# Adjacency-product GNN kernel: the point in each column block where the vector engine turns y into the stationary operand for the second product

A Trainium2 kernel in raw Bass, reviewed for correctness before it was run.

## The reference

~~~python
import numpy as np
import jax
import jax.numpy as jnp
def _softmax(x, axis=-1):
    return jax.nn.softmax(x, axis=axis)
def _gelu(x):
    return jax.nn.gelu(x, approximate=True)
def _silu(x):
    return jax.nn.silu(x)
def _sigmoid(x):
    return jax.nn.sigmoid(x)
def _layernorm(x, axis=-1, eps=1e-05):
    m = jnp.mean(x, axis=axis, keepdims=True)
    v = jnp.var(x, axis=axis, keepdims=True)
    return (x - m) / jnp.sqrt(v + eps)
def _scatter_add(tgt, idx, src, axis=0):
    return tgt.at[idx].add(src)
def _segment_sum(src, seg, n):
    return jax.ops.segment_sum(src, seg, n)
kernel_name = 'mk_adj_resnorm_d2_adj_r2_4a912c'
def setup_inputs(seed: int=0):
    np.random.seed(seed)
    _w = jnp.asarray
    def _rec_inputs():
        import jax
        import jax.numpy as jnp
        _gk = jax.random.key(seed)
        x = 0.0001732 + 1 * jax.random.normal(jax.random.fold_in(_gk, 1), (5120, 64), jnp.float32)
        _a = jax.random.bernoulli(jax.random.fold_in(_gk, 2), 0.003125, (5120, 5120))
        _a = jnp.logical_or(_a, jnp.swapaxes(_a, -1, -2))
        _a = jnp.logical_or(_a, jnp.eye(5120, dtype=bool))
        _af = _a.astype(jnp.float32)
        _af = _af * jax.random.uniform(jax.random.fold_in(_gk, 3), (5120, 5120), jnp.float32, 0.05, 0.02)
        adj = _af
        return (x, adj)
    x, adj = _rec_inputs()
    def _L0_gnn_setup():
        import jax, jax.numpy as jnp
        import numpy as np
        N_USERS = 2048
        N_ITEMS = 3072
        EMB = 64
        LN_EPS = 1e-05
        key = jax.random.key(seed)
        ks = jax.random.split(key, 10)
        N = N_USERS + N_ITEMS
        ego = jax.random.normal(ks[0], (N, EMB), jnp.float32)
        adj = (jax.random.uniform(ks[1], (N, N), jnp.float32) < 0.01).astype(jnp.float32) * 0.02
        xav = float(np.sqrt(6.0 / (EMB + EMB)))
        W_u = jax.random.uniform(ks[2], (EMB, EMB), jnp.float32, -xav, xav)
        W_i = jax.random.uniform(ks[3], (EMB, EMB), jnp.float32, -xav, xav)
        diag_u = jax.random.uniform(ks[4], (N_USERS,), jnp.float32, 0.99, 1.01)
        diag_i = jax.random.uniform(ks[5], (N_ITEMS,), jnp.float32, 0.99, 1.01)
        par_u = jax.random.uniform(ks[6], (2,), jnp.float32, 0.0, 0.99)
        par_i = jax.random.uniform(ks[7], (2,), jnp.float32, 0.0, 0.99)
        ln_gamma = jnp.ones((EMB,), jnp.float32)
        ln_beta = jnp.zeros((EMB,), jnp.float32)
        return {'ego_embeddings': ego, 'adj': adj, 'W_u': W_u, 'diag_u': diag_u, 'par_u': par_u, 'W_i': W_i, 'diag_i': diag_i, 'par_i': par_i, 'ln_gamma': ln_gamma, 'ln_beta': ln_beta}
    _L0_gnn_all = _L0_gnn_setup()
    _L0_gnn_in = {k: v for k, v in _L0_gnn_all.items() if k in ('W_u', 'diag_u', 'par_u', 'W_i', 'diag_i', 'par_i', 'ln_gamma', 'ln_beta')}
    del _L0_gnn_all
    def _L1_gnn_setup():
        import jax, jax.numpy as jnp
        import numpy as np
        N, D, H = (8192, 64, 128)
        GAIN = 0.2
        key = jax.random.key(seed)
        ks = jax.random.split(key, 6)
        X = jax.random.normal(ks[0], (N, D), dtype=jnp.float32)
        t = jax.random.uniform(ks[1], (1,), dtype=jnp.float32)
        Wt = jax.random.uniform(ks[2], (N, N), dtype=jnp.float32)
        B = GAIN * jnp.eye(D, dtype=jnp.float32) + 0.01 * jax.random.normal(ks[3], (D, D), dtype=jnp.float32)
        W1 = jax.random.normal(ks[4], (D + 1, H), dtype=jnp.float32) * (1.0 / np.sqrt(D + 1))
        b1 = jnp.zeros((H,), dtype=jnp.float32)
        W2 = jax.random.normal(ks[5], (H, D), dtype=jnp.float32) * (1.0 / np.sqrt(H))
        b2 = jnp.zeros((D,), dtype=jnp.float32)
        return {'X': X, 't': t, 'Wt': Wt, 'B': B, 'W1': W1, 'b1': b1, 'W2': W2, 'b2': b2}
    _L1_gnn_all = _L1_gnn_setup()
    _L1_gnn_in = {k: v for k, v in _L1_gnn_all.items() if k in ('t', 'B', 'W1', 'b1', 'W2', 'b2')}
    del _L1_gnn_all
    return {'x': x, 'adj': adj, 'L0_gnn_W_u': _L0_gnn_in['W_u'], 'L0_gnn_diag_u': _L0_gnn_in['diag_u'], 'L0_gnn_par_u': _L0_gnn_in['par_u'], 'L0_gnn_W_i': _L0_gnn_in['W_i'], 'L0_gnn_diag_i': _L0_gnn_in['diag_i'], 'L0_gnn_par_i': _L0_gnn_in['par_i'], 'L0_gnn_ln_gamma': _L0_gnn_in['ln_gamma'], 'L0_gnn_ln_beta': _L0_gnn_in['ln_beta'], 'L1_gnn_t': _L1_gnn_in['t'], 'L1_gnn_B': _L1_gnn_in['B'], 'L1_gnn_W1': _L1_gnn_in['W1'], 'L1_gnn_b1': _L1_gnn_in['b1'], 'L1_gnn_W2': _L1_gnn_in['W2'], 'L1_gnn_b2': _L1_gnn_in['b2']}
def reference(x, adj, L0_gnn_W_u, L0_gnn_diag_u, L0_gnn_par_u, L0_gnn_W_i, L0_gnn_diag_i, L0_gnn_par_i, L0_gnn_ln_gamma, L0_gnn_ln_beta, L1_gnn_t, L1_gnn_B, L1_gnn_W1, L1_gnn_b1, L1_gnn_W2, L1_gnn_b2):
    import jax
    import jax.numpy as jnp
    def _L0_gnn_ref(ego_embeddings, adj, W_u, diag_u, par_u, W_i, diag_i, par_i, ln_gamma, ln_beta):
        import jax, jax.numpy as jnp
        import numpy as np
        N_USERS = 2048
        N_ITEMS = 3072
        EMB = 64
        LN_EPS = 1e-05
        nu = diag_u.shape[0]
        res = ego_embeddings
        ego_u = ego_embeddings[:nu]
        ego_i = ego_embeddings[nu:]
        u = par_u[0] * par_u[1] * (diag_u[:, None] * ego_u @ W_u) + ego_u
        i = par_i[0] * par_i[1] * (diag_i[:, None] * ego_i @ W_i) + ego_i
        e = jnp.concatenate([u, i], axis=0)
        h = adj @ (adj.T @ e)
        mu = jnp.mean(h, axis=-1, keepdims=True)
        var = jnp.var(h, axis=-1, keepdims=True)
        out = (h - mu) * jax.lax.rsqrt(var + LN_EPS) * ln_gamma + ln_beta + res
        return out
    def _L1_gnn_ref(X, t, Wt, B, W1, b1, W2, b2):
        import jax, jax.numpy as jnp
        import numpy as np
        N, D, H = (8192, 64, 128)
        GAIN = 0.2
        n = X.shape[0]
        tcol = jnp.broadcast_to(t.reshape(1, 1), (n, 1))
        h = jnp.tanh(jnp.concatenate([X, tcol], axis=1) @ W1 + b1)
        u_intra = h @ W2 + b2
        XB = X @ B.T
        u_comm = Wt @ XB - jnp.sum(Wt, axis=1, keepdims=True) * XB
        return u_intra + u_comm
    x = _layernorm(x + _L0_gnn_ref(x, adj, L0_gnn_W_u, L0_gnn_diag_u, L0_gnn_par_u, L0_gnn_W_i, L0_gnn_diag_i, L0_gnn_par_i, L0_gnn_ln_gamma, L0_gnn_ln_beta), axis=-1)
    x = _layernorm(x + _L1_gnn_ref(x, L1_gnn_t, adj, L1_gnn_B, L1_gnn_W1, L1_gnn_b1, L1_gnn_W2, L1_gnn_b2), axis=-1)
    return x
_drawn_inputs = setup_inputs
def setup_inputs(seed=0):
    import zlib
    import numpy as np
    out = dict(_drawn_inputs(seed))
    spreads = {'L0_gnn_ln_gamma': (1.0, 0.2),
     'L0_gnn_ln_beta': (0.0, 0.1),
     'L1_gnn_b1': (0.0, 0.1),
     'L1_gnn_b2': (0.0, 0.1)}
    factors = {'L0_gnn_diag_u': 8.0, 'L0_gnn_W_i': 5.295, 'L0_gnn_diag_i': 8.0}
    for name, (base, spread) in spreads.items():
        noise = np.random.default_rng([zlib.crc32(name.encode()), seed]).standard_normal(out[name].shape)
        drawn = base * np.exp(spread * noise) if base else spread * noise
        out[name] = jnp.asarray(drawn.astype(out[name].dtype))
    for name, factor in factors.items():
        out[name] = (out[name] * factor).astype(out[name].dtype)
    return out
~~~

## The kernel before

This version passed the check below.

~~~python
from contextlib import ExitStack
import concourse.bass as bass
from concourse import mybir
F32 = mybir.dt.float32
F32R = mybir.dt.float32r
ALU = mybir.AluOpType
ACT = mybir.ActivationFunctionType
AX = mybir.AxisListType
P = 128
D = 64
N = 5120
T = N // P
H = 128
USERS = 2048
LN_EPS = 1e-5
W = 256
NB = N // W
CH = W // P
G = 4
NG = T // G
RAW = 5
U = G // 2
NU = T // U
NAT = 5
DOUBLE = [NG - 1, NG - 2, 0]
P2_AFTER = {1: [0, 1], **{2 * g - 1: [g] for g in range(2, NG - 2)}, NU - 3: [NG - 2], NU - 1: [NG - 1]}
ADD_AFTER = {4: [0], 5: [1], **{2 * g + 3: [g] for g in range(2, NG - 2)}}
ADD_LATE_AFTER = {1: [NG - 2], 3: [NG - 1]}
MAKE_Y_AFTER = 3
X_PARTS = [G, 3 * G, 6 * G, T]
ROUNDS = NG + 4
PIECES = 4
PW = N // PIECES
KP = PW // P
STAGE = 5
TB = 4
LAG = 3
FOLD = 832
SUM_AFTER = [1, 3, 6, 8]
EPI_AT = [*range(4, 10, 2), *range(12, 22, 2), 36]
BANK_YT, BANK_Y = 0, 1
BANK_T = 2
BANK_P2 = 6
BANK_OUT = 1
BANK_ACC = 6
BANK_XST, BANK_E = 6, 7
BANK_H = 2
BANK_X1T, BANK_HID, BANK_Z, BANK_U = 4, 5, 0, 1
def build(nc, x, adj, W_u, diag_u, par_u, W_i, diag_i, par_i, ln_gamma, ln_beta, t, B, W1, b1, W2, b2, out):
    ctx = ExitStack()
    with ctx:
        def sb(name, shape, dt=F32, scope=ctx):
            return scope.enter_context(nc.sbuf_tensor(name, shape, dt))
        def sem(name):
            return ctx.enter_context(nc.semaphore(name))
        ps = ctx.enter_context(nc.psum_tensor("ps", [P, 8, 512], F32))
        ident = sb("ident", [P, P])
        ident_r = sb("ident_r", [P, P], F32R)
        X = sb("X", [P, T, D])
        stat = sb("stat", [P, T, 2 * D], F32R)
        hT = sb("hT", [P, N])
        diag = sb("diag", [P, T])
        wu = sb("wu", [D, D])
        wi = sb("wi", [D, D])
        pars = sb("pars", [P, 4])
        pp = sb("pp", [P, 2])
        gam = sb("gam", [P, D])
        bet = sb("bet", [P, D])
        b2r = sb("b2r", [P, D])
        diag_rows = sb("diag_rows", [T, P])
        Bs = sb("Bs", [D, D])
        BTs = sb("BTs", [D, D])
        w1 = sb("w1", [D, H])
        w1t = sb("w1t", [P, 1])
        b1c = sb("b1c", [P, 1])
        tc = sb("tc", [P, 1])
        hbias = sb("hbias", [P, 1])
        w2 = sb("w2", [H, D])
        minus_half = sb("minus_half", [P, G])
        add_halves = sb("add_halves", [P, D])
        centre = sb("centre", [P, 2, D])
        hid = sb("hid", [P, G * P])
        dump = hT[:, 0:G * (PW - FOLD)].rearrange("p (r c) -> p r c", r=G)
        accT = sb("accT", [P, G * P])
        with ExitStack() as first:
            AT = sb("AT", [P, NG + len(DOUBLE), 2, CH, G * P], F32R, first)
            raw = sb("raw", [P, RAW, G, W], scope=first)
            nat_hi = sb("nat_hi", [P, NAT, U, W], F32R, first)
            nat_lo = sb("nat_lo", [P, NAT, U, W], F32R, first)
            yT = sb("yT", [P, W], scope=first)
            ystat = sb("ystat", [P, CH, 2 * D], F32R, first)
        xs = hT[:, 0:2 * G * D].rearrange("p (s t d) -> p s t d", s=2, d=D)
        ef = hT[:, 2 * G * D:3 * G * D]
        xsT = hT[0:D, 3 * G * D:3 * G * D + G * P]
        SCRATCH = 3 * G * D + G * P
        with ExitStack() as second:
            raw2 = sb("raw2", [P, PIECES, G, PW], scope=second)
            s_hi = sb("s_hi", [P, STAGE, G * P], F32R, second)
            s_lo = sb("s_lo", [P, STAGE, G * P], F32R, second)
            Z = sb("Z", [P, T, D], scope=second)
            R = sb("R", [P, T, D], scope=second)
            a = sb("a", [P, 2, G, D], scope=second)
            sq = sb("sq", [P, 2, G, D + 1], scope=second)
            sums = sb("sums", [P, G], scope=second)
            sqsum = sb("sqsum", [P, 2, G], scope=second)
            rstd = sb("rstd", [P, 2, G], scope=second)
            x1 = sb("x1", [P, 2, G, D], scope=second)
            xT = sb("xT", [D, G * P], scope=second)
            f1 = sb("f1", [P, G, FOLD // 2], scope=second)
            rsp = sb("rsp", [P, T, 2 * PIECES], scope=second)
            rst = sb("rst", [P, G], scope=second)
            o = sb("o", [P, G, D], scope=second)
            oz = sb("oz", [P, G, D], scope=second)
            osq = sb("osq", [P, G, D + 1], scope=second)
            ost = sb("ost", [P, 3, G], scope=second)
        e_consts_in, consts_in = sem("e_consts_in"), sem("consts_in")
        x_in = [sem(f"x_in{i}") for i in range(len(X_PARTS))]
        diag_turned, diag_made, B_turned, BT_made = sem("diag_turned"), sem("diag_made"), sem("B_turned"), sem("BT_made")
        raw_in = [sem(f"raw_in{s}") for s in range(RAW)]
        id_zero, id_made, id_round = sem("id_zero"), sem("id_made"), sem("id_round")
        pp_made, hb_made = sem("pp_made"), sem("hb_made")
        xs_made, xs_turned, xsT_copied, e_mm, e_made = (sem(n) for n in ("xs_made", "xs_turned", "xsT_copied", "e_mm", "e_made"))
        e_sum, e_hi = sem("e_sum"), sem("e_hi")
        x_doubled, base_made = sem("x_doubled"), sem("base_made")
        hT_zeroed, scratch_zeroed = sem("hT_zeroed"), sem("scratch_zeroed")
        hi_ready = sem("hi_ready")
        lo_dve, lo_pool = sem("lo_dve"), sem("lo_pool")
        t_done, at_ready = sem("t_done"), sem("at_ready")
        p1_done, yT_copied, y_turned = sem("p1_done"), sem("yT_copied"), sem("y_turned")
        y_hi, y_ready = sem("y_hi"), sem("y_ready")
        p2_done, h_added = sem("p2_done"), sem("h_added")
        add_made, centre_made, eps_set = sem("add_made"), sem("centre_made"), sem("eps_set")
        h_centred, sq1_made, sq1_summed, rstd1_ready, h_scaled = (
            sem(n) for n in ("h_centred", "sq1_made", "sq1_summed", "rstd1_ready", "h_scaled"))
        sq2_made, sq2_summed, rstd2_ready = sem("sq2_made"), sem("sq2_summed"), sem("rstd2_ready")
        a_ready, a_summed, a_centred, x1_ready = (sem(n) for n in ("a_ready", "a_summed", "a_centred", "x1_ready"))
        half_made, orstd_ready = sem("half_made"), sem("orstd_ready")
        x1_turned, xT_copied, z_mm, hid_mm, hid_made, u_mm = (sem(n) for n in ("x1_turned", "xT_copied", "z_mm", "hid_mm", "hid_made", "u_mm"))
        x1b_made, z_copied, z_hi, z_ready, r_ready = (sem(n) for n in ("x1b_made", "z_copied", "z_hi", "z_ready", "r_ready"))
        raw2_in = [sem(f"raw2_in{c}") for c in range(PIECES)]
        t2_done, hi2_ready, lo2_ready, p3_done = sem("t2_done"), sem("hi2_ready"), sem("lo2_ready"), sem("p3_done")
        turned, fold1, fold2, fold3, fold_summed = (sem(n) for n in ("turned", "fold1", "fold2", "fold3", "fold_summed"))
        act_summed = sem("act_summed")
        acc_copied, o_turned, epi_link = sem("acc_copied"), sem("o_turned"), sem("epi_link")
        stored = sem("stored")
        adj_cols = adj.rearrange("(g r p) c -> p g r c", r=G, p=P)
        out_v = out.rearrange("(t p) d -> p t d", p=P)
        x_v = x.rearrange("(t p) d -> p t d", p=P)
        UT = USERS // P
        E_CONSTS, CONSTS = 7, 8
        RSTD_SCALE = float(D) ** 0.5
        EPI = len(EPI_AT)
        def slot_of(J, g):
            if g in DOUBLE:
                return g + (NG + DOUBLE.index(g) - g) * (J % 2)
            return g
        def acc(m):
            if isinstance(m, int):
                return ps[:, BANK_ACC + m % 2, :]
            return ps[:, bass.ds(m % 2 + BANK_ACC, 1), :].rearrange("p a c -> p (a c)")
        block = ctx.enter_context(nc.Block())
        @block.sync
        def _(sp):
            def load_x(i):
                tiles = slice(X_PARTS[i - 1] if i else 0, X_PARTS[i])
                sp.dma_start(X[:, tiles, :], x_v[:, tiles, :]).then_inc(x_in[i], 16)
            def load_consts():
                with nc.allow_non_contiguous_dma("small constants, once"):
                    for dst, src in (
                        (gam[:, :], ln_gamma.partition_broadcast(P)),
                        (b2r[:, :], b2.partition_broadcast(P)),
                        (Bs[:, :], B),
                        (w1[:, :], W1[0:D, :]),
                        (w1t[:, :], W1[D:D + 1, :].rearrange("a h -> h a")),
                        (b1c[:, :], b1.rearrange("(h a) -> h a", a=1)),
                        (tc[:, :], t.partition_broadcast(P)),
                        (w2[:, :], W2),
                    ):
                        sp.dma_start(dst, src).then_inc(consts_in, 16)
            def load_block(J, peeled):
                first_col = J * W if peeled else sp.snap(J * W)
                for g in range(NG):
                    if peeled and 1 <= g < len(X_PARTS):
                        load_x(g)
                    if peeled and g == RAW:
                        load_consts()
                    s = g % RAW
                    if not peeled or g >= RAW:
                        done = G // U * (NG * J + g - RAW + 1)
                        sp.wait_ge(lo_dve, done)
                        sp.wait_ge(lo_pool, done)
                    sp.dma_start(raw[:, s, :, :], adj_cols[:, g, :, bass.ds(first_col, W)]).then_inc(raw_in[s], 16)
            load_x(0)
            with nc.allow_non_contiguous_dma("small constants, once"):
                sp.dma_start(wu[:, :], W_u).then_inc(e_consts_in, 16)
                sp.dma_start(wi[:, :], W_i).then_inc(e_consts_in, 16)
                sp.dma_start(pars[:, 0:2], par_u.partition_broadcast(P)).then_inc(e_consts_in, 16)
            load_block(0, True)
            with sp.Fori(1, NB) as J:
                load_block(J, False)
            def load_piece(m, c):
                sp.dma_start(raw2[:, c, :, :], adj_cols[:, m, :, c * PW:(c + 1) * PW]).then_inc(raw2_in[c], 16)
            def store(m):
                first_tile = sp.snap(m * G) if not isinstance(m, int) else m * G
                sp.wait_ge(epi_link, EPI * (m + 1))
                sp.dma_start(out_v[:, bass.ds(first_tile, G), :], R[:, bass.ds(first_tile, G), :]).then_inc(stored, 16)
            for c in range(PIECES):
                last = -(-(c + 1) * G * PW // (2 * CH * G * P)) - 1
                sp.wait_ge(p2_done, NG * (NB - 1) + last + 1)
                load_piece(0, c)
            def load_group(m):
                for c in range(PIECES):
                    n = PIECES * (m - 1) + c
                    sp.wait_ge(turned, n + 1)
                    sp.wait_ge(fold1, n + 1)
                    sp.wait_ge(act_summed, n + 1)
                    load_piece(m, c)
            load_group(1)
            with sp.Fori(2, NG) as m:
                load_group(m)
                store(m - 2)
            store(NG - 2)
            store(NG - 1)
            sp.wait_ge(stored, 16 * NG)
        @block.scalar
        def _(act):
            with nc.allow_non_contiguous_dma("small constants, once"):
                for dst, src in (
                    (diag_rows[0:UT, :], diag_u.rearrange("(t p) -> t p", p=P)),
                    (diag_rows[UT:T, :], diag_i.rearrange("(t p) -> t p", p=P)),
                    (pars[:, 2:4], par_i.partition_broadcast(P)),
                    (bet[:, :], ln_beta.partition_broadcast(P)),
                ):
                    act.dma_start(dst, src).then_inc(e_consts_in, 16)
            def copy_xsT(g):
                act.wait_ge(xs_turned, g + 1)
                if g:
                    act.wait_ge(e_mm, g)
                act.copy(xsT, ps[0:D, BANK_XST, :]).then_inc(xsT_copied, 1)
            def copy_yT(J):
                act.wait_ge(p1_done, NU * J)
                act.copy(yT[:, :], ps[:, BANK_YT, 0:W]).then_inc(yT_copied, 1)
            def keep_tiles(J, peeled):
                for g in range(NG):
                    for half in range(2):
                        if peeled and half and g + 2 < NG:
                            copy_xsT(g + 2)
                        u = 2 * (NG * J + g) + half
                        act.wait_ge(t_done, u + 1)
                        if not peeled and half == 0 and g not in DOUBLE:
                            act.wait_ge(p2_done, NG * (J - 1) + g + 1)
                        b0 = BANK_T + 2 * half
                        dst = AT[:, slot_of(J, g), :, :, half * 2 * P:(half + 1) * 2 * P]
                        act.copy(dst.rearrange("p h k (r i) -> p r (h k) i", r=2),
                                 ps[:, b0:b0 + 2, :].rearrange("p r (q i) -> p r q i", i=P)).then_inc(at_ready, 1)
            copy_xsT(0)
            copy_xsT(1)
            keep_tiles(0, True)
            with act.Fori(1, NB) as J:
                copy_yT(J)
                keep_tiles(J, False)
            copy_yT(NB)
            for i in range(ROUNDS):
                if 3 <= i < NG + 3:
                    g = i - 3
                    act.wait_ge(x1_turned, g + 1)
                    if g >= 1:
                        act.wait_ge(hid_mm, g)
                    act.copy(xT[:, :], ps[0:D, BANK_X1T, :]).then_inc(xT_copied, 1)
                if i < NG:
                    act.wait_ge(h_centred, i + 1)
                    if i == 0:
                        act.wait_ge(eps_set, 2)
                    else:
                        act.wait_ge(sq1_summed, i)
                    hv = ps[:, BANK_H + i % 2, :].rearrange("p (t w d) -> p t w d", w=2, d=D)
                    act.square(sq[:, 0, :, 0:D], hv[:, :, 0, :]).then_inc(sq1_made, 1)
                if 1 <= i < NG + 1:
                    g = i - 1
                    act.wait_ge(a_centred, g + 1)
                    if g >= 1:
                        act.wait_ge(sq2_summed, g)
                    act.square(sq[:, 1, :, 0:D], a[:, g % 2, :, :]).then_inc(sq2_made, 1)
                if 3 <= i < NG + 3:
                    g = i - 3
                    tiles = slice(g * G, (g + 1) * G)
                    zv = ps[:, BANK_Z, 0:G * D].rearrange("p (t d) -> p t d", d=D)
                    act.wait_ge(z_mm, g + 1)
                    act.copy(stat[:, tiles, 0:D], zv).then_inc(z_hi, 1)
                    act.copy(Z[:, tiles, :], zv).then_inc(z_copied, 1)
                    act.wait_ge(hid_mm, g + 1)
                    if g == 0:
                        act.wait_ge(hb_made, 1)
                    else:
                        act.wait_ge(u_mm, g)
                    act.activation(hid[:, :], ps[:, BANK_HID, :], ACT.Tanh, bias=hbias[:, 0:1]).then_inc(hid_made, 1)
            def copy_acc(m):
                act.wait_ge(p3_done, T * m)
                act.copy(accT[:, :], acc(m - 1)).then_inc(acc_copied, 1)
            def split_hi(m, peeled):
                for k in range(T):
                    v = T * m + k
                    act.wait_ge(t2_done, v + 1)
                    if not peeled or k >= STAGE:
                        act.wait_ge(p3_done, v - STAGE + 1)
                    act.copy(s_hi[:, k % STAGE, :], ps[:, BANK_T + k % TB, :]).then_inc(hi2_ready, 1)
                    if k == LAG and not peeled:
                        copy_acc(m)
                    if k % KP in SUM_AFTER:
                        c, r = k // KP, SUM_AFTER.index(k % KP)
                        if r == 0:
                            act.wait_ge(raw2_in[c], 16 * (m + 1))
                            if not peeled or c:
                                act.wait_ge(act_summed, PIECES * m + c)
                        ins = act.activation(dump[:, r, :], raw2[:, c, r, FOLD:PW], ACT.Copy,
                                             accum_out=rsp[:, bass.ds(m * G + r, 1), PIECES + c])
                        if r == G - 1:
                            ins.then_inc(act_summed, 1)
            split_hi(0, True)
            with act.Fori(1, NG) as m:
                split_hi(m, False)
            copy_acc(NG)
        @block.gpsimd
        def _(pool):
            pool.memset(ident[:, :], 0.0).then_inc(id_zero, 1)
            pool.wait_ge(id_zero, 1)
            pool.affine_select(out=ident[:, :], in_=ident[:, :], compare_op=ALU.not_equal, fill=1.0, base=0,
                               pattern=[[-1, P]], channel_multiplier=1).then_inc(id_made, 1)
            pool.wait_ge(id_made, 1)
            pool.tensor_tensor(add_halves[:, :], ident[:, 0:D], ident[:, D:2 * D], ALU.add).then_inc(add_made, 1)
            pool.memset(minus_half[:, :], -0.5).then_inc(half_made, 1)
            pool.memset(hT[:, SCRATCH:N], 0.0).then_inc(hT_zeroed, 1)
            def split_lo(J, u):
                half = u % 2
                pool.wait_ge(hi_ready, NU * J + u + 1)
                pool.tensor_tensor(nat_lo[:, u % NAT, 1, :], raw[:, u // 2 % RAW, half * U + 1, :],
                                   nat_hi[:, u % NAT, 1, :].bitcast(F32), ALU.subtract).then_inc(lo_pool, 1)
            for u in range(NU):
                split_lo(0, u)
                if u % 2:
                    g = u // 2
                    xg = X[:, g * G:(g + 1) * G, :]
                    pool.wait_ge(e_made, g + 1)
                    pool.tensor_tensor(xg, xg, xg, ALU.add).then_inc(x_doubled, 1)
                    pool.wait_ge(x_doubled, g + 1)
                    pool.tensor_tensor(xg, xg, bet[:, :].unsqueeze(1).to_broadcast([P, G, D]), ALU.add).then_inc(base_made, 1)
            with pool.Fori(1, NB) as J:
                for u in range(NU):
                    split_lo(J, u)
            pool.wait_ge(p1_done, NB * NU)
            pool.wait_ge(base_made, NG)
            pool.memset(sq[:, :, :, :], LN_EPS * D).then_inc(eps_set, 1)
            pool.memset(osq[:, :, D], LN_EPS * D).then_inc(eps_set, 1)
            def rstd_of(ln, ready):
                pool.tensor_tensor(rstd[:, ln, :], sqsum[:, ln, :], minus_half[:, :], ALU.pow).then_inc(ready, 1)
            for i in range(NG + 2):
                if i >= 2:
                    g = i - 2
                    pool.wait_ge(x1_ready, g + 1)
                    pool.tensor_tensor(R[:, g * G:(g + 1) * G, :], x1[:, g % 2, :, :],
                                       b2r[:, :].unsqueeze(1).to_broadcast([P, G, D]), ALU.add).then_inc(x1b_made, 1)
                if i < NG:
                    pool.wait_ge(sq1_summed, i + 1)
                    rstd_of(0, rstd1_ready)
                if 1 <= i < NG + 1:
                    pool.wait_ge(sq2_summed, i)
                    rstd_of(1, rstd2_ready)
            def rstd_of_out(m):
                pool.wait_ge(epi_link, EPI * m + EPI - 1)
                pool.tensor_tensor(ost[:, 2, :], ost[:, 1, :], minus_half[:, 0:G], ALU.pow).then_inc(orstd_ready, 1)
            def fold(m, peeled):
                for c in range(PIECES):
                    if not peeled and c == 2:
                        rstd_of_out(m - 1)
                    n = PIECES * m + c
                    q = FOLD // 2
                    pool.wait_ge(raw2_in[c], 16 * (m + 1))
                    if not peeled or c:
                        pool.wait_ge(fold_summed, n)
                    pool.tensor_tensor(f1[:, :, :], raw2[:, c, :, 0:q], raw2[:, c, :, q:2 * q], ALU.add).then_inc(fold1, 1)
                    pool.wait_ge(fold1, n + 1)
                    q //= 2
                    pool.tensor_tensor(f1[:, :, 0:q], f1[:, :, 0:q], f1[:, :, q:2 * q], ALU.add).then_inc(fold2, 1)
                    pool.wait_ge(fold2, n + 1)
                    q //= 2
                    pool.tensor_tensor(f1[:, :, 0:q], f1[:, :, 0:q], f1[:, :, q:2 * q], ALU.add).then_inc(fold3, 1)
            fold(0, True)
            with pool.Fori(1, NG) as m:
                fold(m, False)
            rstd_of_out(NG - 1)
        @block.vector
        def _(dve):
            dve.wait_ge(id_made, 1)
            dve.tensor_copy(ident_r[:, :], ident[:, :]).then_inc(id_round, 1)
            dve.wait_ge(e_consts_in, 16 * E_CONSTS)
            dve.tensor_tensor(pp[:, :], pars[:, 0:4:2], pars[:, 1:4:2], ALU.mult).then_inc(pp_made, 1)
            dve.wait_ge(diag_turned, 1)
            dve.tensor_copy(diag[:, :], ps[:, BANK_E, 0:T]).then_inc(diag_made, 1)
            dve.wait_ge(diag_made, 1)
            def scale_x(g):
                if g * G in [0] + X_PARTS:
                    dve.wait_ge(x_in[([0] + X_PARTS).index(g * G)], 16)
                if g >= 2:
                    dve.wait_ge(xs_turned, g - 1)
                dve.tensor_tensor(xs[:, g % 2, :, :], X[:, g * G:(g + 1) * G, :],
                                  diag[:, g * G:(g + 1) * G].unsqueeze(2).to_broadcast([P, G, D]),
                                  ALU.mult).then_inc(xs_made, 1)
            def make_e(g):
                who = 0 if g * G < UT else 1
                dve.wait_ge(e_mm, g + 1)
                if g == 0:
                    dve.wait_ge(pp_made, 1)
                else:
                    dve.wait_ge(e_made, g)
                dve.scalar_tensor_tensor(ef, ps[:, BANK_E, 0:G * D], pp[:, who:who + 1],
                                         X[:, g * G:(g + 1) * G, :].rearrange("p t d -> p (t d)"),
                                         ALU.mult, ALU.add).then_inc(e_sum, 1)
                dve.wait_ge(e_sum, g + 1)
                dst = stat[:, g * G:(g + 1) * G, :]
                ev = ef.rearrange("p (t d) -> p t d", d=D)
                dve.tensor_copy(dst[:, :, 0:D], ev).then_inc(e_hi, 1)
                dve.wait_ge(e_hi, g + 1)
                dve.tensor_tensor(dst[:, :, D:2 * D], ev, dst[:, :, 0:D].bitcast(F32), ALU.subtract).then_inc(e_made, 1)
            scale_x(0)
            scale_x(1)
            make_e(0)
            scale_x(2)
            def split(J, u, peeled):
                n = NU * J + u
                g, half = u // 2, u % 2
                s = g % RAW
                if half == 0:
                    dve.wait_ge(raw_in[s], 16 * (NG // RAW * J + g // RAW + 1))
                if not peeled or u >= NAT:
                    dve.wait_ge(p1_done, n - NAT + 1)
                dve.tensor_copy(nat_hi[:, u % NAT, :, :], raw[:, s, half * U:(half + 1) * U, :]).then_inc(hi_ready, 1)
                dve.wait_ge(hi_ready, n + 1)
                dve.tensor_tensor(nat_lo[:, u % NAT, 0, :], raw[:, s, half * U, :], nat_hi[:, u % NAT, 0, :].bitcast(F32),
                                  ALU.subtract).then_inc(lo_dve, 1)
            def make_y(J):
                dve.wait_ge(y_turned, J)
                yv = ps[:, BANK_Y, 0:CH * D].rearrange("p (k d) -> p k d", d=D)
                dve.tensor_copy(ystat[:, :, 0:D], yv).then_inc(y_hi, 1)
                dve.wait_ge(y_hi, J)
                dve.tensor_tensor(ystat[:, :, D:2 * D], yv, ystat[:, :, 0:D].bitcast(F32), ALU.subtract).then_inc(y_ready, 1)
            def add_h(J, g):
                dve.wait_ge(p2_done, NG * (J - 1) + g + 1)
                cols = hT[:, g * G * P:(g + 1) * G * P]
                dve.tensor_tensor(cols, cols, ps[:, BANK_P2 + g % 2, :], ALU.add).then_inc(h_added, 1)
            def make_consts():
                dve.wait_ge(consts_in, 16 * CONSTS)
                dve.scalar_tensor_tensor(hbias[:, :], w1t[:, :], tc[:, 0:1], b1c[:, :], ALU.mult, ALU.add).then_inc(hb_made, 1)
                dve.wait_ge(add_made, 1)
                dve.tensor_scalar(centre[:, 0, :], add_halves[:, :], -1.0 / D, None, ALU.add).then_inc(centre_made, 1)
                dve.wait_ge(centre_made, 1)
                dve.tensor_tensor(centre[:, 1, :], centre[:, 0, :], gam[:, :], ALU.mult).then_inc(centre_made, 1)
            for u in range(4):
                split(0, u, True)
            for g in range(NG - 1):
                make_e(g + 1)
                if g == NG // 2:
                    make_consts()
                if g + 3 < NG:
                    scale_x(g + 3)
                if g + 2 == NG:
                    dve.wait_ge(e_made, NG)
                    dve.memset(hT[:, 0:SCRATCH], 0.0).then_inc(scratch_zeroed, 1)
                for u in (2 * g + 4, 2 * g + 5):
                    if u < NU:
                        split(0, u, True)
            dve.wait_ge(B_turned, 1)
            dve.tensor_copy(BTs[:, :], ps[0:D, BANK_E, 0:D]).then_inc(BT_made, 1)
            dve.wait_ge(hT_zeroed, 1)
            dve.wait_ge(scratch_zeroed, 1)
            def block_work(J, first):
                for u in range(NU):
                    split(J, u, False)
                    if not first:
                        for g in ADD_LATE_AFTER.get(u, []):
                            add_h(J - 1, g)
                    if u == MAKE_Y_AFTER:
                        make_y(J)
                    for g in ADD_AFTER.get(u, []):
                        add_h(J, g)
            block_work(1, True)
            with dve.Fori(2, NB) as J:
                block_work(J, False)
            for late in ADD_LATE_AFTER.values():
                for g in late:
                    add_h(NB - 1, g)
            make_y(NB)
            def inner_sum(dst, src):
                return dve.tensor_reduce(dst, src, AX.X, ALU.add)
            wide = [P, G, D]
            for i in range(ROUNDS):
                if i < NG:
                    add_h(NB, i)
                if 1 <= i < NG + 1:
                    g = i - 1
                    ag = a[:, g % 2, :, :]
                    hv = ps[:, BANK_H + g % 2, :].rearrange("p (t w d) -> p t w d", w=2, d=D)
                    dve.wait_ge(rstd1_ready, g + 1)
                    if g >= 2:
                        dve.wait_ge(x1_ready, g - 1)
                    dve.scalar_tensor_tensor(ag, hv[:, :, 1, :], RSTD_SCALE,
                                             rstd[:, 0, :].unsqueeze(2).to_broadcast(wide),
                                             ALU.mult, ALU.mult).then_inc(h_scaled, 1)
                    dve.wait_ge(h_scaled, g + 1)
                    dve.tensor_tensor(ag, ag, X[:, g * G:(g + 1) * G, :], ALU.add).then_inc(a_ready, 1)
                if i >= 4:
                    g = i - 4
                    tiles = slice(g * G, (g + 1) * G)
                    dve.wait_ge(z_copied, g + 1)
                    dve.tensor_tensor(stat[:, tiles, D:2 * D], ps[:, BANK_Z, 0:G * D].rearrange("p (t d) -> p t d", d=D),
                                      stat[:, tiles, 0:D].bitcast(F32), ALU.subtract).then_inc(z_ready, 1)
                if 1 <= i < NG + 1:
                    dve.wait_ge(a_ready, i)
                    inner_sum(sums[:, :], ag).then_inc(a_summed, 1)
                if 2 <= i < NG + 2:
                    g = i - 2
                    dve.wait_ge(rstd2_ready, g + 1)
                    if g >= 2:
                        dve.wait_ge(x1b_made, g - 1)
                        dve.wait_ge(x1_turned, g - 1)
                    dve.scalar_tensor_tensor(x1[:, g % 2, :, :], a[:, g % 2, :, :], -RSTD_SCALE,
                                             rstd[:, 1, :].unsqueeze(2).to_broadcast(wide),
                                             ALU.mult, ALU.mult).then_inc(x1_ready, 1)
                if 1 <= i < NG + 1:
                    dve.wait_ge(a_summed, i)
                    dve.scalar_tensor_tensor(ag, sums[:, :].unsqueeze(2).to_broadcast(wide), 1.0 / D, ag,
                                             ALU.mult, ALU.subtract).then_inc(a_centred, 1)
                if i < NG:
                    dve.wait_ge(sq1_made, i + 1)
                    inner_sum(sqsum[:, 0, :], sq[:, 0, :, :]).then_inc(sq1_summed, 1)
                if i >= 4:
                    g = i - 4
                    dve.wait_ge(u_mm, g + 1)
                    dve.wait_ge(x1b_made, g + 1)
                    rg = R[:, g * G:(g + 1) * G, :]
                    dve.tensor_tensor(rg, rg, ps[:, BANK_U, 0:G * D].rearrange("p (t d) -> p t d", d=D),
                                      ALU.add).then_inc(r_ready, 1)
                if 1 <= i < NG + 1:
                    dve.wait_ge(sq2_made, i)
                    inner_sum(sqsum[:, 1, :], sq[:, 1, :, :]).then_inc(sq2_summed, 1)
            def epilogue(m, s):
                if s:
                    dve.wait_ge(epi_link, EPI * m + s)
                rows = bass.ds(m * G, G)
                if s == 0:
                    dve.wait_ge(fold_summed, PIECES * (m + 1))
                    dve.wait_ge(act_summed, PIECES * (m + 1))
                    ins = inner_sum(rst[:, :], rsp[:, rows, :])
                elif s == 1:
                    ins = dve.tensor_tensor(oz[:, :, :], Z[:, rows, :], rst[:, :].unsqueeze(2).to_broadcast(wide), ALU.mult)
                elif s == 2:
                    ins = dve.tensor_tensor(o[:, :, :], R[:, rows, :], oz[:, :, :], ALU.subtract)
                elif s == 3:
                    dve.wait_ge(o_turned, m + 1)
                    ins = dve.tensor_tensor(o[:, :, :], o[:, :, :],
                                            ps[:, BANK_OUT, 0:G * D].rearrange("p (r d) -> p r d", d=D), ALU.add)
                elif s == 4:
                    ins = inner_sum(ost[:, 0, :], o[:, :, :])
                elif s == 5:
                    ins = dve.scalar_tensor_tensor(o[:, :, :], ost[:, 0, :].unsqueeze(2).to_broadcast(wide), 1.0 / D,
                                                   o[:, :, :], ALU.mult, ALU.subtract)
                elif s == 6:
                    ins = dve.tensor_tensor(osq[:, :, 0:D], o[:, :, :], o[:, :, :], ALU.mult)
                elif s == 7:
                    ins = inner_sum(ost[:, 1, :], osq[:, :, :])
                else:
                    dve.wait_ge(orstd_ready, m + 1)
                    ins = dve.scalar_tensor_tensor(R[:, rows, :], o[:, :, :], -RSTD_SCALE,
                                                   ost[:, 2, :].unsqueeze(2).to_broadcast(wide), ALU.mult, ALU.mult)
                ins.then_inc(epi_link, 1)
            def split_lo(m, peeled):
                for k in range(T):
                    v = T * m + k
                    dve.wait_ge(hi2_ready, v + 1)
                    dve.tensor_tensor(s_lo[:, k % STAGE, :], ps[:, BANK_T + k % TB, :],
                                      s_hi[:, k % STAGE, :].bitcast(F32), ALU.subtract).then_inc(lo2_ready, 1)
                    if not peeled and k in EPI_AT:
                        epilogue(m - 1, EPI_AT.index(k))
                    if k % KP == KP - 1:
                        c = k // KP
                        dve.wait_ge(fold3, PIECES * m + c + 1)
                        inner_sum(rsp[:, bass.ds(m * G, G), c], f1[:, :, 0:FOLD // 8]).then_inc(fold_summed, 1)
            split_lo(0, True)
            with dve.Fori(1, NG) as m:
                split_lo(m, False)
            for s in range(EPI):
                epilogue(NG - 1, s)
        @block.tensor
        def _(pe):
            pe.wait_ge(id_made, 1)
            pe.wait_ge(e_consts_in, 16 * E_CONSTS)
            pe.transpose(ps[:, BANK_E, 0:T], diag_rows[:, :], ident[0:T, 0:T]).then_inc(diag_turned, 1)
            def turn_xs(g):
                pe.wait_ge(xs_made, g + 1)
                if g:
                    pe.wait_ge(xsT_copied, g)
                for r in range(G):
                    ins = pe.transpose(ps[0:D, BANK_XST, r * P:(r + 1) * P], xs[:, g % 2, r, :], ident[:, :])
                ins.then_inc(xs_turned, 1)
            def mm_e(g):
                pe.wait_ge(xsT_copied, g + 1)
                if g:
                    pe.wait_ge(e_sum, g)
                else:
                    pe.wait_ge(diag_made, 1)
                w = wu if g * G < UT else wi
                for r in range(G):
                    ins = pe.matmul(ps[:, BANK_E, r * D:(r + 1) * D], xsT[:, r * P:(r + 1) * P], w[:, :],
                                    start=True, stop=True)
                ins.then_inc(e_mm, 1)
            turn_xs(0)
            mm_e(0)
            turn_xs(1)
            def turn_tiles(J, u, peeled):
                n = NU * J + u
                pe.wait_ge(lo_dve, n + 1)
                pe.wait_ge(lo_pool, n + 1)
                if not peeled or u >= 2:
                    pe.wait_ge(at_ready, n - 1)
                for r in range(U):
                    for h, part in enumerate((nat_hi, nat_lo)):
                        for k in range(CH):
                            q = h * CH + k
                            ins = pe.transpose(ps[:, BANK_T + u % 2 * U + r, q * P:(q + 1) * P].bitcast(F32R),
                                               part[:, u % NAT, r, k * P:(k + 1) * P], ident_r[:, :])
                ins.then_inc(t_done, 1)
            def mm_y(u):
                for r in range(U):
                    i = u * U + r
                    for part in (nat_hi, nat_lo):
                        ins = pe.matmul(ps[:, BANK_YT, 0:W], stat[:, i, :], part[:, u % NAT, r, :],
                                        start=(i == 0 and part is nat_hi), stop=(i == T - 1 and part is nat_lo))
                ins.then_inc(p1_done, 1)
            def turn_y(J):
                pe.wait_ge(yT_copied, J)
                for k in range(CH):
                    ins = pe.matmul(ps[:, BANK_Y, k * D:(k + 1) * D], yT[:, k * P:(k + 1) * P], add_halves[:, :],
                                    start=True, stop=True)
                ins.then_inc(y_turned, 1)
            def mm_h(J, g):
                if g == 0:
                    pe.wait_ge(y_ready, J)
                pe.wait_ge(at_ready, 2 * (NG * (J - 1) + g + 1))
                if g >= 2:
                    pe.wait_ge(h_added, NG * (J - 1) + g - 1)
                for k in range(CH):
                    for h in range(2):
                        ins = pe.matmul(ps[:, BANK_P2 + g % 2, :], ystat[:, k, :], AT[:, slot_of(J - 1, g), h, k, :],
                                        start=(k == 0 and h == 0), stop=(k == CH - 1 and h == 1))
                ins.then_inc(p2_done, 1)
            def block_products(J):
                for u in range(NU):
                    if u % 2 == 0:
                        turn_tiles(J, u, False)
                        turn_tiles(J, u + 1, False)
                    if u == 0:
                        turn_y(J)
                    mm_y(u)
                    for g in P2_AFTER.get(u, []):
                        mm_h(J, g)
            pe.wait_ge(id_round, 1)
            for g in range(NG):
                if g + 1 < NG:
                    mm_e(g + 1)
                turn_tiles(0, 2 * g, True)
                pe.wait_ge(e_made, g + 1)
                mm_y(2 * g)
                if g + 2 < NG:
                    turn_xs(g + 2)
                elif g + 1 == NG:
                    pe.wait_ge(consts_in, 16 * CONSTS)
                    pe.transpose(ps[0:D, BANK_E, 0:D], Bs[:, :], ident[0:D, 0:D]).then_inc(B_turned, 1)
                turn_tiles(0, 2 * g + 1, True)
                mm_y(2 * g + 1)
            pe.wait_ge(centre_made, 2)
            pe.wait_ge(BT_made, 1)
            with pe.Fori(1, NB) as J:
                block_products(J)
            turn_y(NB)
            def centre_h(g):
                pe.wait_ge(h_added, NG * (NB - 1) + g + 1)
                if g >= 2:
                    pe.wait_ge(h_scaled, g - 1)
                elif g == 0:
                    pe.wait_ge(at_ready, NB * NU)
                for r in range(G):
                    i = g * G + r
                    ins = pe.matmul(ps[:, BANK_H + g % 2, r * P:(r + 1) * P], hT[:, i * P:(i + 1) * P],
                                    centre[:, :, :].rearrange("p w d -> p (w d)"), start=True, stop=True)
                ins.then_inc(h_centred, 1)
            def turn_x1(g):
                pe.wait_ge(x1_ready, g + 1)
                if g:
                    pe.wait_ge(xT_copied, g)
                for r in range(G):
                    ins = pe.transpose(ps[0:D, BANK_X1T, r * P:(r + 1) * P], x1[:, g % 2, r, :], ident[:, :])
                ins.then_inc(x1_turned, 1)
            def mm_z(g):
                pe.wait_ge(xT_copied, g + 1)
                if g:
                    pe.wait_ge(z_copied, g)
                    pe.wait_ge(z_ready, g)
                for r in range(G):
                    ins = pe.matmul(ps[:, BANK_Z, r * D:(r + 1) * D], xT[:, r * P:(r + 1) * P], BTs[:, :],
                                    start=True, stop=True)
                ins.then_inc(z_mm, 1)
                if g:
                    pe.wait_ge(hid_made, g)
                pe.matmul(ps[:, BANK_HID, :], w1[:, :], xT[:, :], start=True, stop=True).then_inc(hid_mm, 1)
            def mm_u(g):
                pe.wait_ge(hid_made, g + 1)
                if g:
                    pe.wait_ge(r_ready, g)
                for r in range(G):
                    ins = pe.matmul(ps[:, BANK_U, r * D:(r + 1) * D], hid[:, r * P:(r + 1) * P], w2[:, :],
                                    start=True, stop=True)
                ins.then_inc(u_mm, 1)
            for i in range(ROUNDS):
                if i < NG:
                    mm_h(NB, i)
                if 3 <= i < NG + 3:
                    turn_x1(i - 3)
                if i >= 4:
                    mm_u(i - 4)
                if i < NG:
                    centre_h(i)
                if 3 <= i < NG + 3:
                    mm_z(i - 3)
            def turn_chunk(m, k, peeled):
                v = T * m + k
                if k % KP == 0:
                    pe.wait_ge(raw2_in[k // KP], 16 * (m + 1))
                if not peeled or k >= TB:
                    pe.wait_ge(lo2_ready, v - TB + 1)
                for r in range(G):
                    ins = pe.transpose(ps[:, BANK_T + k % TB, r * P:(r + 1) * P],
                                       raw2[:, k // KP, r, (k % KP) * P:(k % KP + 1) * P], ident[:, :])
                ins.then_inc(t2_done, 1)
            def mm_az(m, k):
                pe.wait_ge(lo2_ready, T * m + k + 1)
                ins = pe.matmul(acc(m), stat[:, k, :], s_hi[:, k % STAGE, :], start=(k == 0), stop=False)
                if k % KP == KP - 1:
                    ins.then_inc(turned, 1)
                pe.matmul(acc(m), stat[:, k, :], s_lo[:, k % STAGE, :], start=False,
                          stop=(k == T - 1)).then_inc(p3_done, 1)
            def turn_out(m):
                pe.wait_ge(acc_copied, m)
                for r in range(G):
                    ins = pe.matmul(ps[:, BANK_OUT, r * D:(r + 1) * D], accT[:, r * P:(r + 1) * P], add_halves[:, :],
                                    start=True, stop=True)
                ins.then_inc(o_turned, 1)
            def row_group(m, peeled):
                for k in range(T):
                    turn_chunk(m, k, peeled)
                    if k >= LAG:
                        mm_az(m, k - LAG)
                    elif not peeled:
                        mm_az(m - 1, T - LAG + k)
                    if k == LAG + 2 and not peeled:
                        turn_out(m)
            pe.wait_ge(hid_made, NG)
            pe.wait_ge(z_ready, NG)
            pe.wait_ge(z_copied, NG)
            pe.wait_ge(r_ready, NG)
            row_group(0, True)
            with pe.Fori(1, NG) as m:
                row_group(m, False)
            for k in range(T - LAG, T):
                mm_az(NG - 1, k)
            turn_out(NG)
_INS = ["x", "adj", "L0_gnn_W_u", "L0_gnn_diag_u", "L0_gnn_par_u", "L0_gnn_W_i", "L0_gnn_diag_i", "L0_gnn_par_i",
        "L0_gnn_ln_gamma", "L0_gnn_ln_beta", "L1_gnn_t", "L1_gnn_B", "L1_gnn_W1", "L1_gnn_b1", "L1_gnn_W2", "L1_gnn_b2"]
def kernel(**inputs):
    import numpy as _np
    import concourse.bacc as _bacc
    from concourse import mybir as _mybir
    from concourse.bass_utils import run_bass_kernel_spmd as _run
    nc = _bacc.Bacc("TRN2", target_bir_lowering=False, num_devices=1)
    arrays, args = {}, []
    for name in _INS:
        a = _np.ascontiguousarray(inputs[name])
        arrays[f"in_{name}_dram"] = a
        args.append(nc.dram_tensor(f"in_{name}_dram", a.shape, _mybir.dt.from_np(a.dtype), kind="ExternalInput").ap())
    args.append(nc.dram_tensor("out_0_dram", (N, D), F32, kind="ExternalOutput").ap())
    build(nc, *args)
    r = _run(nc, [arrays], core_ids=[0])
    return r.results[0]["out_0_dram"]
~~~

## The change

The kernel streams `adj` by column blocks, forms `y = adj_block.T @ e`, and accumulates `h += adj_block @ y` into `hT` while the next block is being split and transposed. `make_y` converts the turned `y` into the hi/lo stationary tile `ystat` that the tensor engine needs before any `mm_h` of the block. The change schedules `make_y` one split unit earlier in the vector engine's block loop. `y_ready` then rises sooner and the tensor engine waits less at `mm_h(J, 0)`.

~~~diff
--- before.py
+++ after.py
@@ -25,9 +25,9 @@
 DOUBLE = [NG - 1, NG - 2, 0]
 P2_AFTER = {1: [0, 1], **{2 * g - 1: [g] for g in range(2, NG - 2)}, NU - 3: [NG - 2], NU - 1: [NG - 1]}
 ADD_AFTER = {4: [0], 5: [1], **{2 * g + 3: [g] for g in range(2, NG - 2)}}
 ADD_LATE_AFTER = {1: [NG - 2], 3: [NG - 1]}
-MAKE_Y_AFTER = 3
+MAKE_Y_AFTER = 2
 X_PARTS = [G, 3 * G, 6 * G, T]
 ROUNDS = NG + 4
 PIECES = 4
 PW = N // PIECES
~~~

## The check

The check is the build for the chip, then a run in the instruction-level simulator with its race detector on. The run must end, and the outputs must be finite and agree with the reference within bounds. The ways it can end:

A. it passes
B. a data race: two accesses to the same memory (SBUF, PSUM or DRAM) that nothing orders, a PSUM bank conflict among them
C. a semaphore race: a wait that different increments can meet, or an increment or clear that is not ordered with a wait and can change what the wait sees
D. deadlock or hang: instructions wait on each other for ever, whether the build finds the cycle, the simulator stops, or the run times out
E. NaN or inf turns up in an output or on the way
F. wrong values: finite, but they differ from the reference by more than the check allows
G. a read of memory that was never written or still holds another tile's data, or an access out of bounds
H. the build refuses the kernel: no space, an operand or instruction that the hardware rules do not allow, or a check of the builder such as low-precision accumulation
I. the chip stops the program with an error

## The review, before the run

The only edit is `MAKE_Y_AFTER = 2`. With NG = 10, NU = 20 and NB = 20, the vector engine's order at the head of block J (J ≥ 2) was: split 0, split 1, `add_h(J-1, 8)`, split 2, split 3, `add_h(J-1, 9)`, `make_y(J)`. It is now: split 0, split 1, `add_h(J-1, 8)`, split 2, `make_y(J)`, split 3, `add_h(J-1, 9)`. So `make_y(J)` has moved ahead of the last late addition of the previous block.

**`ystat` reuse.** `make_y(J)` overwrites `ystat`, last read by `mm_h(J-1, 9)`. The old order also covered this through the `p2_done` wait in `add_h(J-1, 9)`. What remains is `dve.wait_ge(y_turned, J)`. `turn_y(J)` follows `mm_h(J-1, 9)` in the PE program, and the Trainium skill's TensorE page says matmuls complete in program order. The kernel already relies on this: the `nat_hi` slots are freed by `p1_done` alone, although earlier transposes read them too. Safe.

**Bank `BANK_P2 + g % 2` (6 and 7).** This is the place that deserves the least trust. `mm_h` protects the bank only by `if g >= 2: pe.wait_ge(h_added, NG * (J - 1) + g - 1)`. For g = 0 and g = 1 no `h_added` wait exists. The bank's previous user there is group 8 or 9 of the preceding block. The only thing holding those two writes back is `if g == 0: pe.wait_ge(y_ready, J)`, which worked because both late additions preceded `make_y(J)`.

- Bank 6: `add_h(J-1, 8)` runs after split 1, still before `make_y(J)`. `y_ready >= J` still covers it.
- Bank 7: `mm_h(J, 1)` writes it with `start=True`. `add_h(J-1, 9)` reads it after split 3, now after `y_ready` has risen. Nothing else links them.

The other PE waits before `mm_h(J, 1)` do not help, among them:
- `lo_dve` and `lo_pool` are needed only for units 0 and 1, since `turn_tiles(2)` comes after `P2_AFTER[1] = [0, 1]`.
- `at_ready >= 2 * (NG*(J-1) + 2)` concerns the earlier block's tiles and was met long ago.

On the vector side, `add_h(J-1, 9)` waits for `p2_done >= NG*(J-2) + 10`. That says the old product is ready, not that the new one has not begun. Split 3's `p1_done >= 20J - 1` is old too.

First instance, J = 2: `make_y(2)` brings `y_ready` to 2. PE runs `mm_h(2, 0)` and then `mm_h(2, 1)` into bank 7. DVE runs split 3 and then reads bank 7 for `add_h(1, 9)`. Split 3 is a 512-element copy plus a 256-element subtract, and `mm_h(2, 0)` is four 512-column matmuls, so the accesses can land close together. It repeats for every J from 2 to 19. This is an unordered PSUM write and read in one bank. If the write won, `hT` would get group 1's partial or full sum in group 9's columns.

J = 1 skips the late additions (`first=True`). After the loop both late additions precede `make_y(NB)`, so `mm_h(NB, 1)` is safe.

**Deadlock.** `make_y(J)` needs `turn_y(J)`, which needs units 0 and 1 split and `yT_copied`. Of the vector engine's additions, `mm_h(J-1, 9)` needs only those up to `add_h(J-1, 7)`, done in the previous trip. No cycle.

**Counts.** `y_hi`, `y_ready`, `h_added` and `p2_done` keep the same totals and order. `y_hi` and `y_ready` still step once per block.

**BANK_Y and yT.** `turn_y(J+1)` follows `mm_h(J, 0)`, which waited for `y_ready >= J`, so the read of bank 1 is finished. Safe.

**Space, shapes, dtypes, initial values.** Unchanged from the passing version.

Chances: A 5%, B 88%, C 1%, D 1%, E 0.5%, F 3%, G 0.5%, H 0.5%, I 0.5%.

Forecast: B

## The result

The version failed with a data race.

~~~text
PsumBankConflict: PSUM bank conflict (core 0): PE WRITE(ps) and the earlier DVE READ(ps) both use PSUM bank 7, partitions 0-31, and nothing orders them: the earlier instruction is DVE instruction #150 and engine PE is only synchronized with DVE instructions through #147. Two engines may not access one 2048-byte PSUM bank within the same 32-partition quadrant at the same time, reads included and whether or not their bytes overlap (here partitions 0-127 on DVE and 0-127 on PE): the bank is one single-ported RAM per partition and the hardware does not arbitrate. On trn2 the NEFF runs to completion and NRT reports TRAINIUM_NC_ERROR_TYPE_PSUM_COLLISION (NRT_EXEC_COMPLETED_WITH_ERR, code 1004), a colliding read can return corrupted data and a colliding Activation or DVE write is mostly dropped; measured for every pairing of a PE write, an Activation read or write and a DVE read or write in one block, clean across quadrants and across banks. Order the two with a semaphore wait, or put them on different banks. (neuron-cc's scheduler fences such pairs, in a pass concourse does not run; Tile serializes the accesses to each PSUM bank.)
Prior Instruction I-1940 : DVE TensorTensor wait:S[p2_done]>=R[DVE_tmp_1937] out=[dt.float32@hT_set+4608:[[5120, 128], [1, 512]]] in=[dt.float32@hT_set+4608:[[5120, 128], [1, 512]], dt.float32@ps_set+3584:[[4096, 128], [1, 512]]] op=AluOpType.add  update:S[h_added]++1
Current Instruction I-3236 :  PE Matmult wait:S[at_ready]>=R[PE_tmp_3233] out=[dt.float32@ps_set+3584:[[4096, 128], [1, 512]]] in=[dt.float32r@AT_set+2048:[[26624, 128], [1, 512]], dt.float32r@ystat_set:[[256, 128], [1, 128]]] start_tensor_calc=True stop_tensor_calc=False tile_size=(128, 128) tile_position=(0, 0) 
~~~

## The repair

A later version passed the same check. Against the failing version:

~~~diff
--- before.py
+++ after.py
@@ -22,11 +22,11 @@
 U = G // 2
 NU = T // U
 NAT = 5
-DOUBLE = [NG - 1, NG - 2, 0]
-P2_AFTER = {1: [0, 1], **{2 * g - 1: [g] for g in range(2, NG - 2)}, NU - 3: [NG - 2], NU - 1: [NG - 1]}
+DOUBLE = [NG - 1, 1, 0]
+P2_AFTER = {1: [0], 2: [1], **{2 * g - 1: [g] for g in range(2, NG - 2)}, NU - 3: [NG - 2], NU - 1: [NG - 1]}
 ADD_AFTER = {4: [0], 5: [1], **{2 * g + 3: [g] for g in range(2, NG - 2)}}
 ADD_LATE_AFTER = {1: [NG - 2], 3: [NG - 1]}
-MAKE_Y_AFTER = 2
+MAKE_Y_AFTER = 3
 X_PARTS = [G, 3 * G, 6 * G, T]
 ROUNDS = NG + 4
 PIECES = 4
~~~

## Why

The fault is a missing order in PSUM bank 7 between two adjacent column blocks. `mm_h(J, g)` writes bank `BANK_P2 + g % 2`. It waits for the vector engine's earlier read of that bank only by `if g >= 2: pe.wait_ge(h_added, NG * (J - 1) + g - 1)`. Groups 0 and 1 have no such wait. Their banks were last used by groups 8 and 9 of the preceding block, whose additions run late, under `ADD_LATE_AFTER = {1: [NG - 2], 3: [NG - 1]}`.

In the passing version, `if g == 0: pe.wait_ge(y_ready, J)` covered both banks by position. In `block_work` at u = 3, `add_h(J - 1, 9)` stands before `make_y(J)`, so `y_ready` reaching J implied that both late reads were past. With `MAKE_Y_AFTER = 2` the vector engine's order is split 2, `make_y(J)`, split 3, `add_h(J-1, 9)`. The semaphore now rises before the read of bank 7.

The message fits this operand by operand:

- The prior instruction reads `ps_set+3584`, which is 7 × 512, and updates `hT_set+4608`, which is 9 × 512. That is `add_h` for group 9.
- The PE matmul writes `ps_set+3584` with `start_tensor_calc=True`, reading `AT_set+2048`. One slot holds 2 × CH × 512 = 2048 elements, so this is slot 1, h = 0, k = 0: the first matmul of `mm_h` for group 1.
- The read is vector instruction #150 and PE is synchronized through #147. Counting back, split 3 is two instructions (#149, #148), and before them comes the subtract of `make_y`, #147, which increments `y_ready`.

The wait on `at_ready` in the message concerns ScalarE's copies of the preceding block's tiles and does not order this vector read.

In the repair, `MAKE_Y_AFTER = 3` removes the fault. It puts `make_y(J)` after both late additions again, so `y_ready >= J` orders `mm_h(J, 0)`, and through PE program order `mm_h(J, 1)`, behind the reads. This is a real order and not a silenced check, though it still lives in the position of two calls. For J = 1 there are no late additions, and for J = NB both precede `make_y(NB)`.

`P2_AFTER = {1: [0], 2: [1], ...}` delays `mm_h(J, 1)` by one unit. By itself it would fall one instruction short. Before `mm_y(2)`, `turn_tiles(J, 3)` waits for `lo_dve` of unit 3, which is #149, while the read is #150. That combination was not run.

`DOUBLE = [NG - 1, 1, 0]` decides which groups alternate between two `AT` slots. Group 1 no longer makes ScalarE wait for its delayed product, and group 8 goes back to a single slot guarded by `p2_done`. Neither line touches bank 7's readers.

The smallest repair that the evidence supports is the one line back to 3; it is the version that passed before. An explicit `h_added` wait in `mm_h` for groups 0 and 1 when J ≥ 2 would make the order independent of placement; not run.

The instruction number fits the first unguarded trip, J = 2: counting the vector program from its start without the waits, 88 instructions precede `block_work(1, True)`, that call issues 50, and `add_h(1, 9)` is the twelfth of the next trip, the 150th in all. If the tool numbers program text and not executed instructions, every trip would give the same number. The evidence does not show whether the two accesses ever overlapped in time: the report calls the read the earlier access and objects to the missing order.

## On a chip

It can do harm, depending on timing. The Trainium skill's PSUM page says that a TensorE write and a VectorE read at once in one bank and quadrant raise an error at the end of the run (status 1004) and mostly give the reader wrong data. By the code, if the write came wholly first, `hT` would take group 1's sum into group 9's columns; no chip run is shown.

## The review in hindsight

The review was right. The deciding step was to list the waits of `mm_h` by group and find that "For g = 0 and g = 1 no `h_added` wait exists", then to ask what else held those two writes back. Naming `y_ready` as the only guard, and noting that it "worked because both late additions preceded `make_y(J)`", made the effect of the moved call plain.

It then separated bank 6, whose read in `add_h(J-1, 8)` after split 1 still precedes `make_y(J)`, from bank 7, and closed three other kinds of PE wait (`lo_dve`, `lo_pool`, `at_ready`) with a reason each. The tool named exactly that pair: the group 9 read and the group 1 write in bank 7. Its bound on the vector side, that `p2_done` only proves the old product ready, was also needed and correct. No real flaw shows.

## What to carry to other kernels

When a call that raises a semaphore moves earlier in an engine's program, list every access that used to stand before it and now stands after it. For each, ask whether a wait on that semaphore elsewhere was silently covering it. In rotating PSUM banks, look at the first few uses of each round: a guard such as `if g >= 2` leaves them to be ordered against the previous round by something else. A checker of order can report such a pair, as here, even when the read came first in that run.
